# A change to a kernel

A Trainium2 kernel in raw Bass. Each change is traced through the code before it is run; then its result is given, and at the end why.

## The inputs

From the reference program:

~~~python
kernel_name = 'mk_xattn_seq_d4_seqx_r8_bd4a74'
~~~

The reference program's inputs, by name, type and shape:

~~~text
x: float32 [4, 256, 128]
ctx_1024: float32 [4, 256, 128]
mask_Bx1x1xS2_if1: int32 [4, 1, 1, 256]
mask_1x1xSxS2_ik0: int32 [1, 1, 256, 256]
mask_BxS2_ik0: int32 [4, 256]
L0_xattn_Wq1: float32 [16, 128, 8]
L0_xattn_Wk1: float32 [16, 128, 8]
L0_xattn_Wv1: float32 [16, 128, 8]
L0_xattn_Wq2: float32 [16, 128, 8]
L0_xattn_Wk2: float32 [16, 128, 8]
L0_xattn_Wv2: float32 [16, 128, 8]
L0_xattn_ln1_g: float32 [128]
L0_xattn_ln1_b: float32 [128]
L0_xattn_ln2_g: float32 [128]
L0_xattn_ln2_b: float32 [128]
L0_xattn_ln3_g: float32 [128]
L0_xattn_ln3_b: float32 [128]
L0_xattn_fc1_w: float32 [128, 128]
L0_xattn_fc1_b: float32 [128]
L0_xattn_fc2_w: float32 [128, 128]
L0_xattn_fc2_b: float32 [128]
L1_xattn_ln_g: float32 [128]
L1_xattn_ln_b: float32 [128]
L1_xattn_wq: float32 [128, 1024]
L1_xattn_bq: float32 [1024]
L1_xattn_wkv: float32 [128, 2048]
L1_xattn_bkv: float32 [2048]
L1_xattn_wo: float32 [1024, 128]
L1_xattn_bo: float32 [128]
L2_xattn_Wq1: float32 [128, 128]
L2_xattn_bq1: float32 [128]
L2_xattn_Wk1: float32 [128, 128]
L2_xattn_bk1: float32 [128]
L2_xattn_Wv1: float32 [128, 128]
L2_xattn_bv1: float32 [128]
L2_xattn_Wo1: float32 [128, 128]
L2_xattn_bo1: float32 [128]
L2_xattn_Wq2: float32 [128, 128]
L2_xattn_bq2: float32 [128]
L2_xattn_Wk2: float32 [128, 128]
L2_xattn_bk2: float32 [128]
L2_xattn_Wv2: float32 [128, 128]
L2_xattn_bv2: float32 [128]
L2_xattn_Wo2: float32 [128, 128]
L2_xattn_bo2: float32 [128]
L2_xattn_Wf1: float32 [512, 128]
L2_xattn_bf1: float32 [512]
L2_xattn_Wf2: float32 [128, 512]
L2_xattn_bf2: float32 [128]
L2_xattn_g1: float32 [128]
L2_xattn_be1: float32 [128]
L2_xattn_g2: float32 [128]
L2_xattn_be2: float32 [128]
L2_xattn_g3: float32 [128]
L2_xattn_be3: float32 [128]
L3_xattn_edge_fea: float32 [1]
L3_xattn_wq: float32 [128, 128]
L3_xattn_bq: float32 [128]
L3_xattn_wk: float32 [128, 128]
L3_xattn_bk: float32 [128]
L3_xattn_wv: float32 [128, 128]
L3_xattn_bv: float32 [128]
L3_xattn_gamma: float32 [128]
L3_xattn_beta: float32 [128]
~~~

## The kernel

This version passes the check below. Parts that the changes do not touch are left out, as marked.

~~~python
from contextlib import ExitStack
import numpy as np
import concourse.bass as bass
from concourse import mybir
F32 = mybir.dt.float32
BF16 = mybir.dt.bfloat16
I32 = mybir.dt.int32
ALU = mybir.AluOpType
ACT = mybir.ActivationFunctionType
AX = mybir.AxisListType
P = 128
B, S, D, H = 4, 256, 128, 16
DK = D // H
HS = 64
T = S // P
# ... lines 16 to 19 left out
PARTS = 3
# ... lines 21 to 25 left out
L0S, L0C, L1, L2S, L2C, L3 = range(6)
LAYERS = [L0S, L0C, L1, L2S, L2C, L3]
STEPS = [(layer, b) for layer in LAYERS for b in range(B)]
N = len(STEPS)
CAUSAL = (L0S, L1)
UNITS = 8
# ... lines 32 to 34 left out
           ("L2.q2", 128), ("L2.k2", 128), ("L2.v2", 128), ("L2.o2", 128), ("L2.f1", 512), ("L2.f2", 512),
           ("L3.q", 128), ("L3.k", 128), ("L3.v", 128)]
ROWS = [("L0.g1", 128), ("L0.b1", 128), ("L0.g2", 128), ("L0.b2", 128), ("L0.g3", 128), ("L0.b3", 128),
        ("L0.fc2b", 128), ("L1.g", 128), ("L1.b", 128), ("L1.bv", 1024), ("L1.bo", 128),
        ("L2.bo1", 128), ("L2.g1", 128), ("L2.be1", 128), ("L2.bo2", 128), ("L2.g2", 128), ("L2.be2", 128),
# ... lines 40 to 46 stand in the diff
        found[name] = (at, at + n)
        at += n
    return found, at
W_AT, W_N = offsets(WEIGHTS)
W_HOME = dict(W_AT)
# ... lines 52 to 60 left out
R_AT, R_N = offsets(ROWS)
C_AT, C_N = offsets(COLS)
K_AT, K_N = offsets(CONSTS)
# ... lines 64 to 66 left out
def narrow(n):
    return 0 <= n < N and STEPS[n][0] != L1
def wide(n):
    return 0 <= n < N and STEPS[n][0] == L1
NARROW = [n for n in range(N) if narrow(n)]
ORD = {n: j for j, n in enumerate(NARROW)}
TAILS = {
# ... lines 74 to 76 left out
    L1: [("out", 0), ("x_turn", 1)],
    L2S: [("turn0", 0), ("turn1", 1.5), ("z_turn", 2), ("out", 3), ("norm", 4), ("x_turn", 5.5)],
    L2C: [("turn0", 0), ("turn1", 1.5), ("z_turn", 2), ("out", 3), ("norm", 4), ("x_turn", 5.5),
          ("ff1a", 6), ("ff1b", 6.5), ("ff2", 7.5), ("norm2", 8.5), ("y_turn", 9.5)],
    L3: [("turn0", 0), ("turn1", 1.5), ("sum", 2), ("norm", 3)],
# ... lines 82 to 88 stand in the diff
    for n, half, p in ((k, 1, 1), (k + 1, 0, 5)):
        if narrow(n) and p == at:
            got.append(("nm", n, half))
    for n, place in ((k - 2, at + UNITS), (k - 1, at)):
        if 0 <= n < N:
            tail = BEFORE_WIDE if STEPS[n] == (L0C, B - 1) else TAILS[STEPS[n][0]]
            got += [(name, n, 0) for name, p in tail if p == place]
    if narrow(k + 2):
        counted = STEPS[k + 2][0] in (L0S, L0C)
# ... lines 98 to 131 stand in the diff
    g, t = divmod(v, T)
    if STEPS[n][0] in CAUSAL and t == 0:
        return [(t, 4 * g, 4, P)]
    return [(t, 4 * g + 2 * x, 2, S) for x in range(2)]
# ... lines 136 to 143 stand in the diff
ADDED = {("y_turn", L0C): (1, "L1.bo"), ("x_turn", L1): (0, "L2.bo1"), ("x_turn", L2S): (1, "L2.bo2"),
         ("x_turn", L2C): (0, "L2.bf2"), ("y_turn", L2C): (1, "L3.bv")}
ADDS = number([(kind, STEPS[n]) for kind, n, _ in PLAN if 0 <= n < N and (kind, STEPS[n][0]) in ADDED])
OUSE = number([(n, h) for n in range(N) for h in range(UNITS if wide(n) else 2)])
def attention_stack_program(nc, x, x_t, ctx, ctx_t, weights, rows, cols, consts, fixed_rows, src_mask, tgt_mask, tgt_mask_t,
                            key_mask, out):
    with ExitStack() as stack:
        def sb(name, shape, dt=F32):
            return stack.enter_context(nc.sbuf_tensor(name, shape, dt))
        def psum(name, shape):
            return stack.enter_context(nc.psum_tensor(name, shape, F32))
        def sem(name):
            return stack.enter_context(nc.semaphore(name))
        w_sb = sb("w_sb", [P, RESIDENT + P])
        row_sb = sb("row_sb", [P, R_N])
        col_sb = sb("col_sb", [P, C_N])
        const_sb = sb("const_sb", [P, K_F32])
        const_bf = sb("const_bf", [P, K_N - K_BF], BF16)
        q_stack = [sb(f"q_stack{i}", [P, H, S], BF16) for i in range(RING)]
        k_stack = [sb(f"k_stack{i}", [P, H, S], BF16) for i in range(RING)]
        qk_sb = [sb(f"qk_sb{i}", [P, 2, S]) for i in range(2)]
        parts = [sb(f"parts{i}", [P, 2, PARTS, S], BF16) for i in range(2)]
# ... lines 166 to 185 stand in the diff
        key_row = [sb(f"key_row{b}", [H, S], BF16) for b in range(B)]
        src_rows = sb("src_rows", [H, B, S], BF16)
        zero_row = sb("zero_row", [H, S], BF16)
        pad_row = sb("pad_row", [H, S], BF16)
        tgt_bias = sb("tgt_bias", [P, T, S], BF16)
# ... lines 191 to 223 left out
        st_ps = [psum(f"st_ps{i}", [P, 1024]) for i in range(2)]
        s_ps = [psum(f"s_ps{i}", [P, 512]) for i in range(2)]
        o_ps = psum("o_ps", [P, 512])
        m_ps = psum("m_ps", [P, 512])
        m_bf = m_ps[:, :].bitcast(BF16)
# ... lines 229 to 242 left out
        v_blank = sem("v_blank")
        blank = sem("blank")
        consts_ready = sem("consts_ready")
        masks_ready = sem("masks_ready")
        work_full = sem("work_full")
        work_free = sem("work_free")
        s_full = sem("s_full")
        s_free = sem("s_free")
        st_full = sem("st_full")
        exp_done = sem("exp_done")
        pv_done = sem("pv_done")
        o_free = sem("o_free")
        q0_ready = sem("q0_ready")
        parts_ready = sem("parts_ready")
        bounced = [sem(f"bounced{i}") for i in range(2)]
        stacked = [sem(f"stacked{i}") for i in range(RING)]
# ... lines 259 to 265 stand in the diff
        var_ready = sem("var_ready")
        rstd_ready = sem("rstd_ready")
        result_ready = sem("result_ready")
        stored = sem("stored")
        bounce = [nc.dram_tensor(f"bounce{i}", [2, PARTS, P, S], BF16, kind="Internal").ap() for i in range(2)]
        def W(name, a=0, n=None):
            lo, hi = W_HOME[name]
            return w_sb[:, lo + a:(hi if n is None else lo + a + n)]
        def R(name, a=0, n=None):
            lo, hi = R_AT[name]
# ... lines 276 to 278 left out
        def C(name, i=0):
            lo = C_AT[name][0] + i
            return col_sb[:, lo:lo + 1]
        def K(name):
            return const_sb[:, K_AT[name][0]:K_AT[name][1]]
        def KB(name):
            return const_bf[:, K_AT[name][0] - K_BF:K_AT[name][1] - K_BF]
        def by_head(ap, heads):
            return ap.unsqueeze(1).to_broadcast([ap.shape[0], heads, ap.shape[1]])
# ... lines 288 to 290 left out
        def step_of(layer, b):
            return STEPS.index((layer, b))
        STARTS_IN = {L0S: 0, L0C: 1, L1: 1, L2S: 0, L2C: 1, L3: 1}
        def split(engine, then_, src, rest_, p):
            then_(engine.tensor_scalar(src, src, CAP, None, ALU.min))
            then_(engine.tensor_copy(p(0), src))
            then_(engine.tensor_tensor(rest_, src, p(0), ALU.subtract))
            then_(engine.tensor_copy(p(1), rest_))
            return engine.tensor_tensor(p(2), rest_, p(1), ALU.subtract)
        block = stack.enter_context(nc.Block())
        @block.sync
        def _(sp):
# ... lines 303 to 306 left out
            sp.dma_start(col_sb[:, :], cols).then_inc(small_loaded, 16)
# ... lines 308 to 323 left out
            def stack_step(n):
# ... lines 325 to 334 left out
                if j >= RING:
                    sp.wait_ge(pv_done, UNITS * NARROW[j - RING] + UNITS)
                sp.wait_ge(bounced[j % 2], 16 * (j // 2 + 1))
                src = bounce[j % 2]
                for a in range(PARTS):
                    part = src[0, a].rearrange("(d h) q -> d (h q)", h=H)
                    sp.dma_start(q_stack[slot][24 * a:24 * a + 24, :, :].rearrange("p h q -> p (h q)"),
                                 part.unsqueeze(0).to_broadcast([PARTS, DK, H * S])).then_inc(stacked[slot], 16)
                every = src[1].rearrange("a (d h) q -> (a d) (h q)", h=H)
                sp.dma_start(k_stack[slot][0:72, :, :].rearrange("p h q -> p (h q)"),
                             every.unsqueeze(0).to_broadcast([PARTS, PARTS * DK, H * S])).then_inc(stacked[slot], 16)
# ... lines 346 to 348 left out
            def late_weights(x):
                for name in LATE[x]:
                    lo, hi = W_AT[name]
                    sp.dma_start(W(name), weights[:, lo:hi]).then_inc(late_loaded[x], 16)
            for kind, n, half in PLAN:
                if kind == "split":
                    store_parts(n)
                elif kind == "v":
                    stack_step(n)
                    if n == B:
                        sp.wait_ge(work_full, WORK[("v", B - 1, 0)] + 1)
                        late_weights("first")
                    elif n == step_of(L2S, 0):
                        sp.wait_ge(work_full, WORK[("v", 2 * B - 1, 0)] + 1)
                        late_weights("second")
                    elif n == step_of(L2C, 0):
                        sp.wait_ge(work_full, WORK[("qk1", step_of(L1, B - 1), UNITS - 1)] + 1)
                        late_weights("third")
                elif kind == "nm":
                    j = ORD[n]
                    sp.wait_ge(work_free, after_use(kind, n, half))
                    sp.dma_start(q_stack[j % RING][NEGMAX_ROW:NEGMAX_ROW + PARTS, 8 * half:8 * half + 8, :],
                                 nm_rows[half][:, :]).then_inc(nm_stacked[half], 16)
# ... lines 372 to 374 left out
            sp.wait_ge(stored, 16 * B)
        @block.gpsimd
        def _(pool):
            steps = [0]
            def then(ins):
                steps[0] += 1
                ins.then_inc(pool_step, 1)
                pool.wait_ge(pool_step, steps[0])
            for b, t in enumerate(v_sb):
                then(nc.gpsimd.memset(t[:, :, :, :], 0.0))
                nc.gpsimd.memset(t[:, :, :, DK:DK + 1], 1.0).then_inc(v_blank, 1)
# ... lines 386 to 393 stand in the diff
                pool.dma_start(ctx_sb[b][:, :, :], ctx[b].rearrange("(t p) d -> p t d", p=P)).then_inc(ctx_loaded, 16)
            pool.wait_ge(stacked[0], 16 * 5)
            pool.dma_start(row_sb[:, :], rows.to_broadcast([P, R_N])).then_inc(rows_loaded, 16)
            for i in range(1, len(W_CUTS) - 1):
                a, z = W_CUTS[i], W_CUTS[i + 1]
                pool.dma_start(w_sb[:, a:z], weights[:, a:z]).then_inc(w_loaded[i], 16)
            def other_loads():
                pool.dma_start(int_src[:, :, :], src_mask.to_broadcast([H, B * S])).then_inc(masks_loaded, 16)
                for i, m in enumerate((tgt_mask, tgt_mask_t)):
                    pool.dma_start(int_tgt[:, i, :, :], m.rearrange("(t p) k -> p t k", p=P)).then_inc(masks_loaded, 16)
                for d in range(DK):
                    pool.dma_start(int_key[H * d:H * d + H, :],
                                   key_mask.unsqueeze(1).to_broadcast([B, H // B, S])).then_inc(masks_loaded, 16)
                for b in range(B):
                    pool.dma_start(ctx_turned[b][:, :], ctx_t[:, b * S:(b + 1) * S]).then_inc(ctx_t_loaded, 16)
            for kind, n, u in PLAN:
                layer, b = STEPS[n] if 0 <= n < N else (None, None)
                if kind == "s" and u % 4 == 3:
                    j, half = ORD[n], u // 4
                    pool.wait_ge(s_free, SBANK[("s", n, u, len(score_banks(n, u)) - 1)] + 1)
                    if j:
                        pool.wait_ge(work_full, after_use("nm", NARROW[j - 1], half))
# ... lines 416 to 422 left out
                if (kind, layer) in ADDED:
                    buffer, bias = ADDED[(kind, layer)]
                    pool.wait_ge(work_full, after_use(kind, n))
# ... lines 426 to 430 left out
        def _(pe):
            def mm(o, lhs, rhs, start):
                return nc.tensor.matmul(o, lhs, rhs, start=start, stop=True, skip_group_check=True)
            def turn(o, i, bf=False):
                ident = KB("ident") if bf else K("ident")
                return nc.tensor.transpose(o, i, ident)
            def bias(o, rhs):
                return mm(o, KB("ident"), rhs, False)
            def bank_heads(ps, heads, width, lo, hi):
                return ps[:, 0:heads * width].rearrange("p (h q) -> p h q", h=heads)[:, :, lo:hi]
            def scores(n, v):
# ... lines 442 to 444 left out
                if v == 0:
                    pe.wait_ge(stacked[j % RING], 16 * 5 * (j // RING + 1))
                    pe.wait_ge(stack_blank[j % RING], 32)
                    if n == step_of(L2S, 0):
                        pe.wait_ge(masks_ready, len(MASKS_AT))
                for x, (t, h0, heads, keys) in enumerate(score_banks(n, v)):
# ... lines 451 to 457 stand in the diff
                    if layer == L0S:
                        last = bias(bank_heads(ps, heads, keys, t * P, (t + 1) * P), by_head(KB("causal"), heads))
                    elif layer == L2S:
                        last = bias(bank_heads(ps, heads, keys, 0, keys), by_head(tgt_bias[:, t, :], heads))
                    last.then_inc(s_full, 1)
            def scores_t(n, u):
                layer, b = STEPS[n]
                i = UNITS * n + u
                if i >= 2:
# ... lines 467 to 485 stand in the diff
                j = ORD[n]
                q, k = q_stack[j % RING], k_stack[j % RING]
                if u % 4 == 0:
                    pe.wait_ge(nm_stacked[u // 4], 16 * (j + 1))
                lo = t * P if layer in CAUSAL else 0
                wq = S - lo
# ... lines 492 to 499 left out
                elif layer == L2S:
                    for x in range(2):
                        last = bias(bank_heads(ps[:, 512 * x:512 * x + 512], 2, S, 0, S),
                                    by_head(tgt_bias_t[:, t, :], 2))
                last.then_inc(st_full, 1)
            def times_v(n, u):
# ... lines 506 to 530 stand in the diff
                    pe.wait_ge(v_blank, b + 1)
                if u % 4 == 0 and OUSE[(n, u // 4)]:
                    pe.wait_ge(o_free, OUSE[(n, u // 4)])
                lo = t * P if layer in CAUSAL else 0
                wq = S - lo
                for e in range(4):
                    last = mm(o_ps[32 * e:32 * e + 32, (g % 2) * S + lo:(g % 2) * S + S],
                              v_sb[b][:, t, 4 * g + e, :], p[:, e * wq:(e + 1) * wq], t == 0)
# ... lines 539 to 563 stand in the diff
                    if layer == L0S:
                        pe.wait_ge(*((x0_loaded, 16) if b == 0 else (x_loaded, 16 * (B - 1))))
                        pe.wait_ge(w_loaded[0], 16)
                        mm(m_ps[:, 0:S], W("L0.q1"), x_turned[b][:, :], True)
# ... lines 568 to 575 left out
                    if layer == L2C:
                        pe.wait_ge(late_loaded["second"], 16 * len(LATE["second"]))
                        pe.wait_ge(ctx_t_loaded, 16 * B)
# ... lines 579 to 588 left out
                if kind == "count":
                    pe.wait_ge(q0_ready, COUNTS[n])
                    return mm(m_ps[0:H, 0:S], q0_own[:, :], qk_sb[ORD[n] % 2][:, 1, :], True)
                if kind == "nm":
                    pe.wait_ge(nm_parts_ready, 2 * ORD[n] + u + 1)
# ... lines 594 to 604 stand in the diff
                    if t == 0:
                        pe.wait_ge(o_free, OUSE[(n, 1)] + 1)
                    for g in range(4):
                        last = turn(m_ps[:, g * P:(g + 1) * P], o_sb[:, g, t * P:(t + 1) * P])
# ... lines 609 to 613 left out
                if kind == "out":
                    if layer == L1:
                        pe.wait_ge(w_loaded[3], 16)
                        pe.wait_ge(o_free, OUSE[(n, UNITS - 1)] + 1)
# ... lines 618 to 664 left out
                if kind.startswith("v1_"):
                    t, half = divmod(int(kind[-1]), 2)
                    if kind == "v1_0":
                        pe.wait_ge(w_loaded[2], 16)
                    return mm(m_ps[:, :], kvn_turned[b][:, t * P:(t + 1) * P], W("L1.v", half * 512, 512), True)
                raise ValueError(kind)
# ... lines 671 to 677 stand in the diff
                elif kind == "pv":
# ... lines 679 to 686 stand in the diff
                        pe.wait_ge(work_free, use)
                    made = qk_wide(n, u) if kind == "qk1" else piece(kind, n, u)
                    made.then_inc(work_full, 1)
        @block.scalar
        def _(act):
            def full(kind, n, u=0):
                act.wait_ge(work_full, WORK[(kind, n, u)] + 1)
            def biased(o, i, c):
                return nc.scalar.activation(o, i, ACT.Identity, bias=c, scale=1.0)
# ... lines 696 to 712 stand in the diff
                    j = ORD[n]
                    if j and half == 0:
                        act.wait_ge(work_full, WORK[("turn1", NARROW[j - 1], 0)] + 1)
                    nc.scalar.activation(o_sb[:, 2 * half:2 * half + 2, :],
                                         o_ps[:, :].rearrange("p (g q) -> p g q", g=2), ACT.Copy).then_inc(o_free, 1)
                elif kind == "qk":
# ... lines 719 to 721 left out
                    if j >= 2:
                        act.wait_ge(parts_ready, j - 1)
                        act.wait_ge(bounced[j % 2], 16 * (j // 2))
                        if ("count", NARROW[j - 2], 0) in WORK:
                            act.wait_ge(work_full, WORK[("count", NARROW[j - 2], 0)] + 1)
                    if layer in (L0S, L0C):
                        both = m_ps[:, :].rearrange("p (w q) -> p w q", w=2)
                        nc.scalar.activation(first, both, ACT.Copy)
                        nc.scalar.activation(q[:, :, :], both, ACT.Copy).then_inc(work_free, 1)
                    else:
                        bq, bk = {L2S: ("L2.bq1", "L2.bk1"), L2C: ("L2.bq2", "L2.bk2"), L3: ("L3.bq", "L3.bk")}[layer]
                        if layer == L3 and b == 0:
                            act.wait_ge(masks_ready, len(MASKS_AT))
                        for o in (first, q):
                            if layer == L3:
                                nc.scalar.activation(o[:, 0, :], m_ps[:, 0:S], ACT.Identity,
                                                     bias=q_gate_bias[:, :], scale=q_gate[:, :])
                            else:
                                biased(o[:, 0, :], m_ps[:, 0:S], C(bq))
                            ins = biased(o[:, 1, :], m_ps[:, S:2 * S], C(bk))
                        ins.then_inc(work_free, 1)
                elif kind == "nm":
                    full(kind, n, u)
# ... lines 745 to 779 stand in the diff
                elif kind == "x_turn":
                    full(kind, n)
                    if layer == L0S:
                        nc.scalar.activation(ctxm_turned[b][:, :], m_ps[:, S:2 * S], ACT.Copy)
                    nc.scalar.activation(x_turned[b][:, :], m_ps[:, 0:S], ACT.Copy).then_inc(work_free, 1)
                elif kind == "kv_turn":
                    full(kind, n)
                    nc.scalar.activation(kvn_turned[b][:, :], m_ps[:, 0:S], ACT.Copy).then_inc(work_free, 1)
                elif kind == "y_turn":
                    full(kind, n)
                    nc.scalar.activation(x_turned[b][:, :], m_ps[:, 0:S], ACT.Copy).then_inc(work_free, 1)
                elif kind in ("ff1", "ff1a", "ff1b"):
                    full(kind, n)
                    cs = {"ff1": [0], "ff1a": [0, 1], "ff1b": [2, 3]}[kind]
                    for x, c in enumerate(cs):
                        ins = nc.scalar.activation(hidden[:, c, :], m_ps[:, x * S:(x + 1) * S], ACT.Relu,
                                                   bias=C("L0.fc1b") if layer == L0C else C("L2.bf1", c), scale=1.0)
                    ins.then_inc(work_free, 1)
        @block.vector
        def _(dve):
            steps = [0]
            def then(ins):
                steps[0] += 1
                ins.then_inc(dve_step, 1)
                dve.wait_ge(dve_step, steps[0])
            def full(kind, n, u=0):
                dve.wait_ge(work_full, WORK[(kind, n, u)] + 1)
            v = nc.vector
# ... lines 808 to 813 stand in the diff
                    v.tensor_scalar(src_rows[:, :, :], int_src[:, :, :], 0.0, NEG, ALU.is_equal,
                                    ALU.mult).then_inc(masks_ready, 1)
                elif part <= 2:
                    v.tensor_scalar((tgt_bias, tgt_bias_t)[part - 1][:, :, :], int_tgt[:, part - 1, :, :], 0.0, NEG,
                                    ALU.is_equal, ALU.mult).then_inc(masks_ready, 1)
                else:
# ... lines 820 to 823 left out
                    v.tensor_scalar(pad_row[:, :], key_f[0:H, :], key_min[0:H, :], PAD * DK ** 0.5, ALU.subtract,
                                    ALU.mult).then_inc(masks_ready, 1)
            def moments(y):
                for t in range(T):
                    ins = v.bn_stats(stats[:, t, :], y[:, t, :])
                then(ins)
                for t in range(T):
                    ins = v.bn_aggr(mean_var[:, t, :], stats[:, t, :])
                ins.then_inc(var_ready, 1)
            def normalise(o, y, g, beta, summed, sem_of=None):
                dve.wait_ge(var_ready, NORMS[summed] + 1)
                for t in range(T):
                    ins = v.scalar_tensor_tensor(out=xh_sb[:, t, :], in0=y[:, t, :], scalar=mean_var[:, t, 0:1],
# ... lines 837 to 839 left out
                for t in range(T):
                    ins = v.scalar_tensor_tensor(out=o[:, t, :], in0=xh_sb[:, t, :], scalar=rstd[:, t:t + 1],
# ... lines 842 to 844 left out
                else:
                    ins.then_inc(sem_of, 1)
# ... lines 847 to 849 left out
            for kind, n, u in PLAN:
                layer, b = STEPS[n]
                old = res[b][STARTS_IN[layer]]
                if kind == "s":
                    j = ORD[n]
                    if j >= 2 and u % 4 == 0:
                        dve.wait_ge(nm_parts_ready, 2 * (j - 2) + u // 4 + 1)
                    for x, (t, h0, heads, keys) in enumerate(score_banks(n, u)):
                        i = SBANK[("s", n, u, x)]
                        dve.wait_ge(s_full, i + 1)
# ... lines 860 to 888 stand in the diff
                    dve.wait_ge(work_free, after_use("qk", n))
                    if layer in (L0S, L0C):
                        if COUNTS[n] > 1:
                            dve.wait_ge(work_full, WORK[("count", n - 1, 0)] + 1)
                        v.tensor_scalar(q0_own[:, :], K("own_head"), q[:, 0, 0:1], None, ALU.mult).then_inc(q0_ready, 1)
# ... lines 894 to 896 left out
                elif kind == "count":
# ... lines 898 to 901 left out
                    v.tensor_scalar(nonzero[:, :], m_ps[0:H, 0:S], 0.0, None, ALU.not_equal).then_inc(work_free, 1)
                    dve.wait_ge(work_free, after_use(kind, n))
                    then(v.tensor_reduce(length[:, :], nonzero[:, :], AX.X, ALU.add))
                    lo, hi = K_AT["key"]
                    v.tensor_scalar(key_row[b][:, :], const_sb[0:H, lo:hi], length[:, :], NEG, ALU.is_ge,
                                    ALU.mult).then_inc(key_row_ready, 1)
                    if layer == L0S:
                        if b == 0:
                            dve.wait_ge(tok_loaded, 16 * B)
                        row_mask(live0[b], res[b][0])
                elif kind.startswith("v1_"):
                    t, half = divmod(int(kind[-1]), 2)
                    full(kind, n)
                    if kind == "v1_0" and b >= 2:
                        dve.wait_ge(pv_done, UNITS * (n - 2) + UNITS)
                    v.tensor_tensor(v1_sb[b % 2][:, t, half * 512:half * 512 + 512], m_ps[:, :],
                                    R("L1.bv", half * 512, 512), ALU.add).then_inc(work_free, 1)
                elif kind in ("turn0", "turn1"):
# ... lines 920 to 923 left out
                    if t == 0 and layer in (L2S, L2C) and Z_TURNS[n] > 1:
                        last = [m for m in Z_TURNS if m < n][-1]
                        dve.wait_ge(work_full, WORK[("z_turn", last, 0)] + 1)
                    v.tensor_tensor(z_sb[:, t, :].rearrange("p (h d) -> p h d", d=DK), heads[:, :, 0:DK],
                                    rec[:, :].unsqueeze(2).to_broadcast([P, H, DK]), ALU.mult).then_inc(work_free, 1)
                elif kind == "sum":
                    dve.wait_ge(work_free, after_use("turn1", n))
# ... lines 931 to 933 left out
                    else:
                        live = live0[b] if layer == L0S else live1[b]
                        for t in range(T):
                            ins = v.scalar_tensor_tensor(out=y_sb[:, t, :], in0=z_sb[:, t, :], scalar=live[:, t:t + 1],
# ... lines 938 to 953 left out
                elif kind == "live":
# ... lines 955 to 959 left out
                    for t in range(T):
                        ins = v.tensor_scalar(ctxm_sb[:, t, :], ctx_sb[b][:, t, :], live1[b][:, t:t + 1], None, ALU.mult)
# ... lines 962 to 964 left out
                elif kind == "kv_norm":
                    dve.wait_ge(work_full, kvn_last_read(kind, n))
                    normalise(kvn_sb, ctx_sb[b], "L1.g", "L1.b", ("kv_sum", n, 0), kv_ready)
                elif kind == "out":
# ... lines 969 to 972 left out
                    v.tensor_tensor(summed[:, :, :], m_ps[:, 0:S].rearrange("p (t d) -> p t d", t=T), old[:, :, :],
                                    ALU.add).then_inc(work_free, 1)
                    if layer != L1:
                        dve.wait_ge(work_free, after_use(kind, n))
                        moments(y_sb)
                elif kind == "ff2":
                    full(kind, n)
                    if layer == L0C:
                        v.tensor_tensor(xh_sb[:, :, :], m_ps[:, 0:S].rearrange("p (t d) -> p t d", t=T), R2("L0.fc2b"),
                                        ALU.add).then_inc(work_free, 1)
                        dve.wait_ge(work_free, after_use(kind, n))
                        for t in range(T):
                            ins = v.scalar_tensor_tensor(out=y_sb[:, t, :], in0=xh_sb[:, t, :],
# ... lines 986 to 988 left out
                    else:
                        dve.wait_ge(bias_added, ADDS[("x_turn", (L2C, b))] + 1)
                        v.tensor_tensor(y_sb[:, :, :], m_ps[:, 0:S].rearrange("p (t d) -> p t d", t=T), res[b][0][:, :, :],
                                        ALU.add).then_inc(work_free, 1)
                        dve.wait_ge(work_free, after_use(kind, n))
# ... lines 994 to 1001 left out
                elif kind == "norm3":
                    last = kvn_last_read(kind, n)
                    if last:
                        dve.wait_ge(work_full, last)
# ... lines 1006 to 1013 left out
def shape_constants():
    c = np.zeros((P, K_N), np.float32)
    i = np.arange(P)
    c[:, slice(*K_AT["ident"])] = np.eye(P)
    c[:, slice(*K_AT["causal"])] = np.where(i[None, :] > i[:, None], NEG, 0)
# ... lines 1019 to 1029 stand in the diff
    words[MASK_ROW - PARTS * PARTS * DK:] = 0x3F803F80
    return words.view(np.float32)
def kernel(**inputs):
    import concourse.bacc as bacc
    from concourse.bass_utils import run_bass_kernel_spmd
# ... lines 1035 to 1088 left out
~~~

## The check

Each version is built for the chip and then run in the instruction-level simulator with its race detector on. The run must end, and the outputs must be finite and agree with the reference within bounds. A version can fail by a data race, a semaphore race, a deadlock, NaN or inf, wrong values, a read of memory that it has not written, or a refusal by the build. The simulator fills memory that was never written with NaN and refuses most reads of bytes that still belong to an earlier tile.

## Change 1, to the kernel above

~~~diff
--- before.py
+++ after.py
@@ -40,7 +40,7 @@
         ("L2.bf2", 128), ("L2.g3", 128), ("L2.be3", 128), ("L3.bv", 128), ("L3.g", 128), ("L3.b", 128)]
 COLS = [("L0.fc1b", 1), ("L1.bq", 8), ("L1.bk", 8), ("L2.bq1", 1), ("L2.bk1", 1), ("L2.bq2", 1), ("L2.bk2", 1),
         ("L2.bf1", 4), ("L2.bv1", 1), ("L2.bv2", 1), ("L3.bq", 1), ("L3.bk", 1)]
-CONSTS = [("own_head", 16), ("key", 256), ("ident", 128), ("causal", 128), ("causalT", 128), ("pick", 256)]
+CONSTS = [("own_head", 16), ("key", 256), ("ident", 128), ("causal", 128), ("causalT", 128)]
 def offsets(table):
     at, found = 0, {}
     for name, n in table:
@@ -82,7 +82,7 @@
 }
 BEFORE_WIDE = [("turn0", 0), ("turn1", 1), ("sum", 2), ("norm", 2.5), ("x_turn", 3), ("ff1", 3.5), ("ff2", 4),
                ("norm2", 4.5), ("again", 5), ("norm3", 5.5), ("y_turn", 6)]
-NO_BANK = ("st", "pv", "s", "s1", "sum", "norm", "live", "norm2", "again", "norm3", "split", "kv_sum", "kv_norm",
+NO_BANK = ("st", "pv", "s", "scale", "exp", "pt", "sum", "norm", "live", "norm2", "again", "norm3", "split", "kv_sum", "kv_norm",
            "masks")
 def pieces_at(k, at):
     got = []
@@ -98,34 +98,39 @@
         got += [(name, k + 2, 0) for name, p in (("qk", 2.5), ("split", 3.5), ("count", 4.5), ("v", 5.5))
                 if p == at and (name != "count" or counted)]
     if wide(k + 2):
-        places = (3.5, 4.5, 5.5) if narrow(k) else (6.5, 7, 7.5)
+        places = (3.5, 4.5, 5.5) if narrow(k) else (6, 6.5, 7)
         got += [(name, k + 2, 0) for name, p in zip(("kv_sum", "kv_norm", "kv_turn"), places) if p == at]
     if wide(k + 1):
-        got += [(f"v1_{i}", k + 1, 0) for i, p in enumerate((1, 3, 5, 7)) if p == at]
+        got += [(f"v1_{i}", k + 1, 0) for i, p in enumerate((1.5, 3.5, 5.5, 7.5)) if p == at]
     if k == B - 1 and at in MASKS_AT:
         got.append(("masks", k, MASKS_AT.index(at)))
     return got
+WIDE_AT = (512, 0)
 MASKS_AT = (0.5, 5.5, 6.5, 7.5)
 def make_plan():
     plan = []
     for k in range(-2, N + 2):
         for u in range(UNITS):
             i = UNITS * k + u
-            for name, ahead in (("s1", 2), ("qk1", 3)):
-                n, p = divmod(i + ahead, UNITS)
-                if wide(n):
-                    plan.append((name, n, p))
-            if 0 <= i + 1 < UNITS * N:
-                plan.append(("st", *divmod(i + 1, UNITS)))
+            one, two, three = (divmod(i + ahead, UNITS) for ahead in (1, 2, 3))
+            if narrow(one[0]) and i + 1 >= 0:
+                plan.append(("st", *one))
+            if wide(one[0]):
+                plan.append(("scale", *one))
+            if wide(two[0]):
+                plan.append(("st", *two))
+            if wide(three[0]):
+                plan.append(("qk1", *three))
+            if wide(two[0]):
+                plan.append(("exp", *two))
             if narrow(k + 1):
                 plan.append(("s", k + 1, u))
             plan += pieces_at(k, u)
             if 0 <= k < N:
                 plan.append(("pv", k, u))
             plan += pieces_at(k, u + 0.5)
-            n, p = divmod(i + 2, UNITS)
-            if wide(n):
-                plan.append(("nm1", n, p))
+            if wide(one[0]):
+                plan.append(("pt", *one))
     return plan
 PLAN = make_plan()
 def score_banks(n, v):
@@ -136,8 +141,11 @@
 def number(events):
     return {e: i for i, e in enumerate(events)}
 WORK = number([e for e in PLAN if e[0] not in NO_BANK])
-SBANK = number([(kind, n, v, x) for kind, n, v in PLAN if kind in ("s", "s1")
+SBANK = number([(kind, n, v, x) for kind, n, v in PLAN if kind in ("s", "pt")
                 for x in range(len(score_banks(n, v)) if kind == "s" else 2)])
+SBANK_OF_WIDE = {i: e[0] == "pt" for e, i in SBANK.items()}
+def after_sbank(i):
+    return i if i and SBANK_OF_WIDE[i] != SBANK_OF_WIDE[i - 1] else i - 1
 def after_use(kind, n, u=0):
     return WORK[(kind, n, u)] + 1
 NORMS = number([e for e in PLAN if e[0] in ("sum", "again", "kv_sum", "ff2") or e[0] == "out" and narrow(e[1])])
@@ -166,20 +174,18 @@
         rest = sb("rest", [P, 2, S])
         v_sb = [sb(f"v_sb{b}", [P, T, H, 32]) for b in range(B)]
         v1_sb = [sb(f"v1_sb{i}", [P, T, H * HS]) for i in range(2)]
-        q1_sb = [sb(f"q1_sb{i}", [P, 2, S]) for i in range(3)]
-        k1_sb = [sb(f"k1_sb{i}", [P, S]) for i in range(3)]
+        q1_sb = [sb(f"q1_sb{i}", [P, 2, S]) for i in range(2)]
+        k1_sb = [sb(f"k1_sb{i}", [P, S]) for i in range(2)]
         ctx1_t = sb("ctx1_t", [P, UNITS, S])
-        rec1 = sb("rec1", [P, S])
-        ones = sb("ones", [P, HS])
+        probs1_t = sb("probs1_t", [P, 3 * S])
+        negmax1 = [sb(f"negmax1_{i}", [P, T, 2]) for i in range(2)]
+        sums1 = [sb(f"sums1_{i}", [P, T, 2]) for i in range(2)]
+        rec1 = sb("rec1", [P, T, 2])
         probs = [sb(f"probs{i}", [P, 4 * S]) for i in range(2)]
         negmax = [sb(f"negmax{i}", [P, T, H]) for i in range(2)]
         nm_rest = sb("nm_rest", [P, T, 8])
         nm_parts = [sb(f"nm_parts{i}", [P, T, PARTS, 8], BF16) for i in range(2)]
         nm_rows = [sb(f"nm_rows{i}", [PARTS * 8, S], BF16) for i in range(2)]
-        nm1 = sb("nm1", [P, T, 2])
-        nm1_rest = sb("nm1_rest", [P, T, 2])
-        nm1_parts = sb("nm1_parts", [P, T, P], BF16)
-        nm1_rows = [sb(f"nm1_rows{i}", [P, S], BF16) for i in range(2)]
         q0_own = sb("q0_own", [P, H])
         nonzero = sb("nonzero", [H, S])
         length = sb("length", [H, 1])
@@ -259,7 +265,8 @@
         key_row_ready = sem("key_row_ready")
         nm_parts_ready = sem("nm_parts_ready")
         nm_stacked = [sem(f"nm_stacked{i}") for i in range(2)]
-        nm1_parts_ready = sem("nm1_parts_ready")
+        max1_ready = sem("max1_ready")
+        scaled = sem("scaled")
         x_ready = sem("x_ready")
         kv_ready = sem("kv_ready")
         y_ready = sem("y_ready")
@@ -386,8 +393,6 @@
             then(nc.gpsimd.memset(zero_row[:, :], 0.0))
             for t in q1_sb:
                 then(nc.gpsimd.memset(t[:, :, :], 0.0))
-            then(nc.gpsimd.memset(ones[:, :], 1.0))
-            then(nc.gpsimd.memset(nm1_parts[:, :, :], 0.0))
             nc.gpsimd.memset(minus_half[:, :], -0.5).then_inc(blank, 1)
             pool.wait_ge(blank, 1)
             for b in range(B):
@@ -451,7 +456,7 @@
                     i = SBANK[("s", n, v, x)]
                     ps = s_ps[i % 2]
                     if i >= 2:
-                        pe.wait_ge(s_free, i - 1)
+                        pe.wait_ge(s_free, after_sbank(i))
                     for e in range(heads):
                         last = mm(ps[:, e * keys:(e + 1) * keys], q[0:SCORE_ROWS, h0 + e, t * P:(t + 1) * P],
                                   k[0:SCORE_ROWS, h0 + e, 0:keys], e == 0)
@@ -467,19 +472,14 @@
                     pe.wait_ge(exp_done, i - 1)
                 ps = st_ps[i % 2]
                 if wide(n):
-                    pair = UNITS * b + u
-                    pe.wait_ge(work_free, after_use("nm1", n, u))
-                    q, k, nm = q1_sb[pair % 3], k1_sb[pair % 3], nm1_rows[pair % 2]
-                    pick = KB("pick").rearrange("p (e k) -> p e k", e=2)
-                    for t in range(T):
-                        wq = S - t * P
+                    pe.wait_ge(work_free, after_use("qk1", n, u))
+                    q, k = q1_sb[u % 2], k1_sb[u % 2]
+                    for t in (1, 0):
+                        lo, keys = WIDE_AT[t], (t + 1) * P
                         for e in range(2):
-                            o = ps[:, 512 * t + e * wq:512 * t + (e + 1) * wq]
-                            mm(o, k[:, t * P:(t + 1) * P], q[:, e, t * P:S], e == 0)
-                        for e in range(2):
-                            o = ps[:, 512 * t + e * wq:512 * t + (e + 1) * wq]
-                            mm(o, pick[:, e, :], nm[:, t * P:S], False)
-                        last = bias(bank_heads(ps[:, 512 * t:512 * t + 512], 2, wq, 0, P), by_head(KB("causalT"), 2))
+                            mm(ps[:, lo + e * keys:lo + (e + 1) * keys], q[:, e, t * P:(t + 1) * P], k[:, 0:keys], e == 0)
+                        last = bias(bank_heads(ps[:, lo:lo + 2 * keys], 2, keys, t * P, (t + 1) * P),
+                                    by_head(KB("causal"), 2))
                     last.then_inc(st_full, 1)
                     return
                 g, t = divmod(u, T)
@@ -506,25 +506,20 @@
                 layer, b = STEPS[n]
                 i = UNITS * n + u
                 p = probs[i % 2]
-                pe.wait_ge(exp_done, i + 1)
                 if wide(n):
-                    use = OUSE[(n, u)]
                     if u == 0:
                         pe.wait_ge(work_free, after_use("v1_3", n))
-                    pe.wait_ge(o_free, use)
+                    pe.wait_ge(s_free, SBANK[("pt", n, u, 1)] + 1)
+                    pe.wait_ge(o_free, OUSE[(n, u)])
                     for t in range(T):
                         wq = S - t * P
                         for e in range(2):
                             h = 2 * u + e
-                            mm(o_ps[HS * e:HS * e + HS, t * P:S], v1_sb[b % 2][:, t, h * HS:(h + 1) * HS],
-                               p[:, 512 * t + e * wq:512 * t + (e + 1) * wq], t == 0)
-                    for t in range(T):
-                        wq = S - t * P
-                        for e in range(2):
-                            last = mm(o_ps[HS * e:HS * e + HS, S + t * P:2 * S], ones[:, :],
-                                      p[:, 512 * t + e * wq:512 * t + (e + 1) * wq], False)
+                            last = mm(o_ps[HS * e:HS * e + HS, t * P:S], v1_sb[b % 2][:, t, h * HS:(h + 1) * HS],
+                                      probs1_t[:, 512 * t + e * wq:512 * t + (e + 1) * wq], t == 0)
                     last.then_inc(pv_done, 1)
                     return
+                pe.wait_ge(exp_done, i + 1)
                 g, t = divmod(u, T)
                 if u == 0:
                     pe.wait_ge(work_free, after_use("v", n))
@@ -539,25 +534,23 @@
                 last.then_inc(pv_done, 1)
             def qk_wide(n, u):
                 b = STEPS[n][1]
-                pair = UNITS * b + u
                 if u == 0:
                     pe.wait_ge(w_loaded[1], 16)
                     pe.wait_ge(w_loaded[2], 16)
                 mm(m_ps[:, 0:S], W("L1.q", u * P, P), x_turned[b][:, :], True)
                 return mm(m_ps[:, S:2 * S], W("L1.k", u * P, P), kvn_turned[b][:, :], False)
-            def scores_wide(n, u):
-                b = STEPS[n][1]
-                pair = UNITS * b + u
-                q, k = q1_sb[pair % 3], k1_sb[pair % 3]
-                pe.wait_ge(work_free, after_use("qk1", n, u))
-                for x, t in enumerate((1, 0)):
-                    i = SBANK[("s1", n, u, x)]
-                    ps = s_ps[i % 2]
-                    pe.wait_ge(s_free, i - 1)
-                    keys = (t + 1) * P
+            def turn_probs(n, u):
+                i = UNITS * n + u
+                pe.wait_ge(scaled, i - UNITS * step_of(L1, 0) + 1)
+                for x in range(T):
+                    bank = SBANK[("pt", n, u, x)]
+                    ps, wq = s_ps[bank % 2], S - x * P
+                    pe.wait_ge(s_free, after_sbank(bank))
                     for e in range(2):
-                        mm(ps[:, e * keys:(e + 1) * keys], q[:, e, t * P:(t + 1) * P], k[:, 0:keys], e == 0)
-                    bias(bank_heads(ps, 2, keys, t * P, (t + 1) * P), by_head(KB("causal"), 2)).then_inc(s_full, 1)
+                        for t in range(x, T):
+                            p = probs[i % 2][:, WIDE_AT[t] + e * (t + 1) * P + x * P:][:, 0:P]
+                            last = turn(ps[:, e * wq + (t - x) * P:e * wq + (t - x + 1) * P], p)
+                    last.then_inc(s_full, 1)
             def piece(kind, n, u):
                 layer, b = STEPS[n]
                 if kind == "qk":
@@ -594,11 +587,6 @@
                     for t in range(T):
                         last = turn(m_bf[0:PARTS * 8, t * P:(t + 1) * P],
                                     nm_parts[u][:, t, :, :].rearrange("p a h -> p (a h)"), bf=True)
-                    return last
-                if kind == "nm1":
-                    pe.wait_ge(nm1_parts_ready, UNITS * b + u + 1)
-                    for t in range(T):
-                        last = turn(m_bf[:, t * P:(t + 1) * P], nm1_parts[:, t, :], bf=True)
                     return last
                 if kind in ("turn0", "turn1"):
                     t = int(kind[-1])
@@ -671,7 +659,7 @@
             pe.wait_ge(small_loaded, 48)
             pe.wait_ge(consts_ready, 2)
             for kind, n, u in PLAN:
-                if kind in NO_BANK and kind not in ("st", "pv", "s", "s1"):
+                if kind in NO_BANK and kind not in ("st", "pv", "s", "pt"):
                     continue
                 if kind == "st":
                     scores_t(n, u)
@@ -679,8 +667,8 @@
                     times_v(n, u)
                 elif kind == "s":
                     scores(n, u)
-                elif kind == "s1":
-                    scores_wide(n, u)
+                elif kind == "pt":
+                    turn_probs(n, u)
                 else:
                     use = WORK[(kind, n, u)]
                     if use:
@@ -696,17 +684,32 @@
             act.wait_ge(small_loaded, 48)
             for kind, n, u in PLAN:
                 layer, b = STEPS[n]
-                if kind == "st":
-                    i = UNITS * n + u
+                i = UNITS * n + u
+                if kind == "st" and narrow(n):
                     if i >= 2:
                         act.wait_ge(pv_done, i - 1)
                     act.wait_ge(st_full, i + 1)
-                    if wide(n):
-                        size, scale = 3 * S, HS ** -0.5
-                    else:
-                        size, scale = (512 if layer in CAUSAL and u % T else 1024), DK ** -0.5
+                    size = 512 if layer in CAUSAL and u % T else 1024
                     nc.scalar.activation(probs[i % 2][:, 0:size], st_ps[i % 2][:, 0:size], ACT.Exp,
-                                         scale=scale).then_inc(exp_done, 1)
+                                         scale=DK ** -0.5).then_inc(exp_done, 1)
+                elif kind == "exp":
+                    act.wait_ge(pv_done, i - 1)
+                    act.wait_ge(max1_ready, i - UNITS * step_of(L1, 0) + 1)
+                    for t in (1, 0):
+                        for e in range(2):
+                            at = slice(WIDE_AT[t] + e * (t + 1) * P, WIDE_AT[t] + (e + 1) * (t + 1) * P)
+                            ins = nc.scalar.activation(probs[i % 2][:, at], st_ps[i % 2][:, at], ACT.Exp,
+                                                       bias=negmax1[i % 2][:, t, e:e + 1], scale=1.0,
+                                                       accum_out=sums1[i % 2][:, t, e:e + 1])
+                    ins.then_inc(exp_done, 1)
+                elif kind == "pt":
+                    act.wait_ge(pv_done, i)
+                    for x in range(T):
+                        bank = SBANK[("pt", n, u, x)]
+                        act.wait_ge(s_full, bank + 1)
+                        size = 2 * (S - x * P)
+                        nc.scalar.activation(probs1_t[:, 512 * x:512 * x + size], s_ps[bank % 2][:, 0:size],
+                                             ACT.Copy).then_inc(s_free, 1)
                 elif kind == "pv" and narrow(n) and u % 4 == 3:
                     half = u // 4
                     act.wait_ge(pv_done, UNITS * n + u + 1)
@@ -745,35 +748,21 @@
                     if ORD[n]:
                         act.wait_ge(nm_stacked[u], 16 * ORD[n])
                     nc.scalar.activation(nm_rows[u][:, :], m_bf[0:PARTS * 8, 0:S], ACT.Copy).then_inc(work_free, 1)
-                elif kind == "nm1":
-                    pair = UNITS * b + u
-                    full(kind, n, u)
-                    if pair >= 2:
-                        act.wait_ge(st_full, UNITS * step_of(L1, 0) + pair - 1)
-                    nc.scalar.activation(nm1_rows[pair % 2][:, :], m_bf[:, 0:S], ACT.Copy).then_inc(work_free, 1)
                 elif kind == "qk1":
                     pair = UNITS * b + u
                     full(kind, n, u)
                     if pair == 0:
                         act.wait_ge(blank, 1)
-                    if pair >= 3:
-                        act.wait_ge(st_full, UNITS * step_of(L1, 0) + pair - 2)
+                        act.wait_ge(consts_ready, 3)
+                    if pair >= 2:
+                        act.wait_ge(st_full, i - 1)
+                    q = q1_sb[u % 2]
                     for e in range(2):
                         half = slice(HS * e, HS * e + HS)
                         lo = C_AT["L1.bq"][0] + u
-                        nc.scalar.activation(q1_sb[pair % 3][half, e, :], m_ps[half, 0:S], ACT.Identity,
-                                             bias=col_sb[half, lo:lo + 1], scale=1.0)
-                    biased(k1_sb[pair % 3][:, :], m_ps[:, S:2 * S], C("L1.bk", u)).then_inc(work_free, 1)
-                elif kind == "v":
-                    full(kind, n)
-                    if n >= B:
-                        act.wait_ge(pv_done, UNITS * (n - B) + UNITS)
-                    else:
-                        act.wait_ge(v_blank, b + 1)
-                    for t in range(T):
-                        ins = nc.scalar.activation(v_sb[b][:, t, :, 0:DK],
-                                                   m_ps[:, t * P:(t + 1) * P].rearrange("p (h d) -> p h d", d=DK), ACT.Copy)
-                    ins.then_inc(work_free, 1)
+                        nc.scalar.activation(q[half, e, :], m_ps[half, 0:S], ACT.Identity,
+                                             bias=col_sb[half, lo:lo + 1], scale=HS ** -0.5)
+                    biased(k1_sb[u % 2][:, :], m_ps[:, S:2 * S], C("L1.bk", u)).then_inc(work_free, 1)
                 elif kind == "z_turn":
                     full(kind, n)
                     biased(z_turned[:, :], m_ps[:, 0:S], C("L2.bv1" if layer == L2S else "L2.bv2")).then_inc(work_free, 1)
@@ -808,6 +797,8 @@
             dve.wait_ge(small_loaded, 48)
             v.tensor_copy(const_bf[:, 0:P], K("ident")).then_inc(consts_ready, 1)
             v.tensor_copy(const_bf[:, P:K_N - K_BF], const_f).then_inc(consts_ready, 1)
+            lo, hi = C_AT["L1.bq"]
+            v.tensor_scalar(col_sb[:, lo:hi], col_sb[:, lo:hi], HS ** -0.5, None, ALU.mult).then_inc(consts_ready, 1)
             def masks(part):
                 if part == 0:
                     dve.wait_ge(masks_loaded, 16 * (3 + DK))
@@ -860,29 +851,29 @@
                         v.tensor_reduce(negmax[j % 2][:, t, h0:h0 + heads],
                                         s_ps[i % 2][:, 0:heads * keys].rearrange("p (h k) -> p h k", h=heads),
                                         AX.X, ALU.max, negate=True).then_inc(s_free, 1)
-                elif kind == "s1":
-                    pair = UNITS * b + u
-                    for x, t in enumerate((1, 0)):
-                        i = SBANK[("s1", n, u, x)]
-                        keys = (t + 1) * P
-                        dve.wait_ge(s_full, i + 1)
-                        v.tensor_reduce(nm1[:, t, :],
-                                        s_ps[i % 2][:, 0:2 * keys].rearrange("p (h k) -> p h k", h=2),
-                                        AX.X, ALU.max, negate=True).then_inc(s_free, 1)
-                    dve.wait_ge(s_free, i + 1)
-                    if pair == 0:
-                        dve.wait_ge(blank, 1)
-                    if pair:
-                        pn, pu = divmod(UNITS * n + u - 1, UNITS)
-                        dve.wait_ge(work_full, WORK[("nm1", pn, pu)] + 1)
-                    split(v, then, nm1[:, :, :], nm1_rest[:, :, :],
-                          lambda a: nm1_parts[:, :, 2 * a:2 * a + 2]).then_inc(nm1_parts_ready, 1)
+                elif kind == "st" and wide(n):
+                    i = UNITS * n + u
+                    dve.wait_ge(st_full, i + 1)
+                    for t in (1, 0):
+                        lo, keys = WIDE_AT[t], (t + 1) * P
+                        ins = v.tensor_reduce(negmax1[i % 2][:, t, :],
+                                              st_ps[i % 2][:, lo:lo + 2 * keys].rearrange("p (h k) -> p h k", h=2),
+                                              AX.X, ALU.max, negate=True)
+                    ins.then_inc(max1_ready, 1)
+                elif kind == "scale":
+                    i = UNITS * n + u
+                    dve.wait_ge(exp_done, i + 1)
+                    then(v.reciprocal(rec1[:, :, :], sums1[i % 2][:, :, :]))
+                    for t in (1, 0):
+                        lo, keys = WIDE_AT[t], (t + 1) * P
+                        p = probs[i % 2][:, lo:lo + 2 * keys].rearrange("p (h k) -> p h k", h=2)
+                        ins = v.tensor_tensor(p, p, rec1[:, t, :].unsqueeze(2).to_broadcast([P, 2, keys]), ALU.mult)
+                    ins.then_inc(scaled, 1)
                 elif kind == "pv" and wide(n):
                     dve.wait_ge(pv_done, UNITS * n + u + 1)
-                    then(v.reciprocal(rec1[:, :], o_ps[:, S:2 * S]))
                     if u == 0 and b:
                         dve.wait_ge(work_full, WORK[("out", n - 1, 0)] + 1)
-                    v.tensor_tensor(ctx1_t[:, u, :], o_ps[:, 0:S], rec1[:, :], ALU.mult).then_inc(o_free, 1)
+                    v.tensor_copy(ctx1_t[:, u, :], o_ps[:, 0:S]).then_inc(o_free, 1)
                 elif kind == "split":
                     j = ORD[n]
                     q, p = qk_sb[j % 2], parts[j % 2]
@@ -1019,11 +1010,6 @@
     c[:, slice(*K_AT["causalT"])] = np.where(i[:, None] > i[None, :], NEG, 0)
     c[:, slice(*K_AT["own_head"])] = i[:, None] % H == np.arange(H)[None, :]
     c[:, slice(*K_AT["key"])] = np.arange(S)[None, :]
-    pick = np.zeros((P, 2, P), np.float32)
-    for a in range(PARTS):
-        for e in range(2):
-            pick[2 * a + e, e, :] = 1
-    c[:, slice(*K_AT["pick"])] = pick.reshape(P, 2 * P)
     return c
 def fixed_rows():
     words = np.zeros((ALL_ROWS - PARTS * PARTS * DK, H * S // 2), np.uint32)
~~~

### Trace

1. The diff, hunk by hunk.
 - CONSTS drops "pick", so K_N shrinks.
 - NO_BANK drops "s1" and gains "scale", "exp", "pt".
 - pieces_at moves kv_* to 6, 6.5, 7 and v1_* to the half places; WIDE_AT is added; make_plan emits st, scale, qk1, exp, pt at new offsets.
 - SBANK counts "pt" in place of "s1"; after_sbank is added.
 - SBUF: q1_sb and k1_sb go from 3 to 2; ones and the nm1 buffers go; probs1_t, negmax1, sums1 and a small rec1 arrive.
 - Semaphores: nm1_parts_ready goes; max1_ready and scaled arrive.
 - gpsimd loses two memsets.
 - PE: scores uses after_sbank; scores_t wide part, times_v wide part, qk_wide and turn_probs change; the nm1 piece goes.
 - ScalarE: st is narrow only; exp and pt arrive; nm1 goes; qk1 folds in the scale; the `elif kind == "v":` block is removed.
 - VectorE: col_sb bias scaling with a third consts_ready increment; s1 is replaced by st, scale and a copying pv.
 - shape_constants drops pick.

2. Constants and space. Do "ident", "causal", "causalT" keep their places? They precede "pick", so their offsets hold. SBUF per partition: removed are one q1 (2048), one k1 (1024), the old rec1 (1024), ones (256), nm1_parts (512), nm1_rows (1024) and small ones; added are probs1_t (3072) and tiny ones. The total falls, so no space refusal arises here.

3. Bias scaling. `v.tensor_scalar(col_sb[:, lo:hi], col_sb[:, lo:hi], HS ** -0.5, ...)` is in place after small_loaded 48, and its reader is ScalarE's qk1, which at pair 0 has `act.wait_ge(consts_ready, 3)`. The PE wait on consts_ready 2 is met by the first two of three increments from the same queue in FIFO order. q becomes (m + 8b/8)/8 in effect: scale HS^-0.5 on the product and on the bias, so both terms carry it once. exp then uses scale 1.0 with negmax1. Consistent.

4. Wide slots. STEPS has L1 at n = 8..11, so wide i runs 64..95. st(64) is emitted at i = 62, qk1(64) at 61. st writes st_ps[i % 2] after exp_done ≥ i-1, so exp(i-2) has read the bank; VectorE's max of i-2 is before that exp by max1_ready. exp(i) waits max1_ready ≥ i-63, which sits behind st_full ≥ i+1. probs[i % 2] is written after pv_done ≥ i-1, so the transposes of i-2 are over. Each bank holds 2·256 columns for t = 1 (0..511) and 2·128 for t = 0 (512..767), inside [P, 1024]. Transposes give 128×128 into s_ps at e·wq+(t-x)·P, at most 512 columns. It fits.

5. Could exp(j+2) on ScalarE block PE? At iteration j it waits pv_done ≥ j+1, that is pv(j), which PE issues after the integer-place pieces. qk1(j+3) precedes exp in the plan, so its evacuation is not behind it. With one ScalarE piece at most at an integer place (x_turn 3, y_turn 6, kv_turn 7), and v1_* at halves on VectorE, PE reaches pv(j) without needing that evacuation. No cycle here.

6. s banks. At k = 11, s(12,u) and pt(11,u+1) alternate. after_sbank returns i where the kind differs, so all earlier banks must be freed before bank i is written, and VectorE and ScalarE increments cannot stand in for each other. pt(i) on ScalarE waits pv_done ≥ i, and pv(i-1) lies earlier on PE. It advances.

7. The removed "v" block. Which waits went with it, and which remain? The minus lines take away `full(kind, n)`, the copy into `v_sb[b][:, t, :, 0:DK]`, and `ins.then_inc(work_free, 1)`. Is "v" moved to another engine? The added lines on VectorE are st, scale, pv and the bias scaling; none names "v". `kind.startswith("v1_")` does not match "v". VectorE's partly left-out branches are not altered, and in the passing version ScalarE's increment was the one for this piece. ScalarE's remaining branches are st, exp, pt, pv, qk, nm, qk1, z_turn, x_turn, kv_turn, y_turn, ff1; none takes "v".

8. Does the plan still carry "v"? pieces_at still has `("v", 5.5)` for narrow k+2, and NO_BANK does not hold "v", so WORK numbers it and PE still executes it with `made.then_inc(work_full, 1)`.

9. First trips by hand. k = -2: qk(0) at 2.5 is WORK 0, count(0) at 4.5 is WORK 1, v(0) at 5.5 is WORK 2. k = -1: the first banked piece is qk(1) at 2.5, WORK 3. PE issues qk(0); ScalarE evacuates, work_free = 1. PE issues count(0) after work_free ≥ 1; VectorE evacuates, work_free = 2. PE issues v(0) after work_free ≥ 2; work_full = 3. Nobody evacuates, so work_free stays 2. PE passes s(0,0..2) and reaches qk(1): `pe.wait_ge(work_free, use)` with use = 3. It is never met.

10. Can anything later raise work_free? ScalarE's next is qk(1), which needs work_full ≥ 4 from the stopped PE. VectorE's evacuations likewise need work_full ≥ 5, and its split(1) waits work_free ≥ after_use("qk", 1) = 4. SP's later stacking waits on bounces that follow from split(1). All queues stop. Even without qk(1), times_v(0,0) has `pe.wait_ge(work_free, after_use("v", n))`, which asks for 3.

11. Could another fault come sooner? Up to qk(1) only narrow layer-0 work of step 0 has run, with unchanged buffers; s banks use after_sbank(i) = i-1 there, as the kinds match. m_ps keeps v(0) untouched, so no overwrite or stale read occurs. v_sb's missing values would matter only after pv, which is never reached.

12. Weighing. The wide-path rewrite traced holds together, but the removed ScalarE "v" evacuation leaves work_free one short at WORK 3 on every schedule. The forecast is a hang with PE waiting for work_free ≥ 3 before qk of step 1.

Verdict before the run: it deadlocks (chance of passing: 3 in 100).

### Result

The version deadlocked.

~~~text
DeadlockException: Deadlock detected!
simulate(): machine quiescent with 22 timeline(s) still parked — deadlock:
  core 0 I-1103: parked on SemWait { wait: SyncWait { sync_type: semaphore, id: 126, ant_name: Some("work_free"), wait_mode: sem_ge_imm, wait_value: Some(3), wait_reg: None }, receive_overhead_ns: 12 }
  core 0 I-431: parked on SemWait { wait: SyncWait { sync_type: semaphore, id: 128, ant_name: Some("s_free"), wait_mode: sem_ge_imm, wait_value: Some(6), wait_reg: None }, receive_overhead_ns: 35 }
  core 0 I-5769: parked on SemWait { wait: SyncWait { sync_type: semaphore, id: 125, ant_name: Some("work_full"), wait_mode: sem_ge_imm, wait_value: Some(4), wait_reg: None }, receive_overhead_ns: 8 }
[cut]
~~~

## Trying a fix

Steps 7 to 9 found it: with ScalarE's `v` branch removed, `v(0)` never raises `work_free` to the awaited 3. The `work_full` wait for 4 and the `s_free` wait for 6 follow from the stopped TensorE. The printed message is cut.

~~~diff
--- before.py
+++ after.py
@@ -764,4 +764,14 @@
                                              bias=col_sb[half, lo:lo + 1], scale=HS ** -0.5)
                     biased(k1_sb[u % 2][:, :], m_ps[:, S:2 * S], C("L1.bk", u)).then_inc(work_free, 1)
+                elif kind == "v":
+                    full(kind, n)
+                    if n >= B:
+                        act.wait_ge(pv_done, UNITS * (n - B) + UNITS)
+                    else:
+                        act.wait_ge(v_blank, b + 1)
+                    for t in range(T):
+                        ins = nc.scalar.activation(v_sb[b][:, t, :, 0:DK],
+                                                   m_ps[:, t * P:(t + 1) * P].rearrange("p (h d) -> p h d", d=DK), ACT.Copy)
+                    ins.then_inc(work_free, 1)
                 elif kind == "z_turn":
                     full(kind, n)
~~~

The restored branch waits for `v(n)`, copies it into `v_sb` and supplies one `work_free` increment, so `qk(1)` can start and `times_v` reads written values. It adds no buffer or semaphore. The remaining risk is the wide path, which the first run never reached: `exp`, `scale` and `pt` on shared banks. Recounting their waits on `pv_done`, `exp_done` and `max1_ready` shows each buffer released before reuse, so a pass is likely. Chance of passing: 90 in 100.

The patched version passed the check.

The run confirms that the restored branch lets PE pass `qk(1)` and the program end with outputs within bounds; it was not run on a chip. The patch cures the fault: `v_sb` gets its values and `work_free` its increment. It gives up nothing of the wide-path rewrite, since it undoes only the deletion of this branch, which `make_plan` still needs. No other kind in the printed plan has lost its evacuation. The recount before the run named too few waits: the `s_ps` banks that `pt` shares with `s` are released through `s_free`, and `q1_sb` and `k1_sb` through `st_full`.

## Why change 1 failed

The rule comes from the code: every banked piece needs one `work_free` increment from the engine that evacuates it, because PE executes `pe.wait_ge(work_free, use)` before the next one. Before the change, ScalarE's "v" branch supplied that increment together with the copy into `v_sb`. A chip would hang too, since PE's semaphore wait has no increment left to meet it (not run).

The trace in hindsight. Steps 7 to 9 decided it, and they hold.

Step 4 is false in "Each bank holds 2·256 columns": `st_ps` is [P, 1024] fp32, 4096 bytes per partition, so two 2 KiB banks; t = 1 fills the first and t = 0 takes 256 columns of the second.

Step 5's list "(x_turn 3, y_turn 6, kv_turn 7)" is incomplete: the x_turn of `L1: [("out", 0), ("x_turn", 1)]` and nm(12,0) at 5, among others, are ScalarE pieces at integer places too, still one per place where `exp` is issued.

Step 10 omits that VectorE would stop earlier, at s(0,3), before split(1). The patched version keeps the wide-path rewrite, so its check bears out the conclusions of steps 3 to 6, for the simulator only.

To carry over. When a diff removes a branch of an engine's dispatch over a shared plan, check whether the plan still emits that kind and which increments other engines count on from it.
